# A change to a kernel

A Trainium2 kernel in raw Bass. Each change is traced through the code before it is run; then its result is given, and at the end why.

## The inputs

From the reference program:

~~~python
kernel_name = 'mk_adaln_d1_jaxref_r8_f7d8bc'
~~~

The reference program's inputs, by name, type and shape:

~~~text
L0_attn_x: float32 [16, 512, 128]
L0_attn_Win: float32 [128, 256]
L0_attn_bin_: float32 [256]
L0_attn_Bp: float32 [256, 16]
L0_attn_Cp: float32 [16, 256]
L0_attn_Dp: float32 [256]
L0_attn_Wout: float32 [256, 128]
L0_attn_bout: float32 [128]
L0_ffn_Wr: float32 [128, 8]
L0_ffn_br: float32 [8]
L0_ffn_W1: float32 [8, 128, 512]
L0_ffn_b1: float32 [8, 512]
L0_ffn_g1: float32 [8, 512]
L0_ffn_be1: float32 [8, 512]
L0_ffn_W2: float32 [8, 512, 128]
L0_ffn_b2: float32 [8, 128]
L0_ffn_g2: float32 [8, 128]
L0_ffn_be2: float32 [8, 128]
L0_c: float32 [16, 128]
L0_wmod: float32 [128, 768]
~~~

## The kernel

This version passes the check below. Parts that the changes do not touch are left out, as marked.

~~~python
from contextlib import ExitStack
import concourse.bass as bass
from concourse import mybir
def adaln_ssm_moe_kernel(nc, x_in, win_in, bin_in, bp_in, cp_in, dp_in, wout_in, bout_in, wr_in, br_in,
                         w1_in, b1_in, g1_in, be1_in, w2_in, b2_in, g2_in, be2_in, c_in, wmod_in, out):
    F32, F32R, BF16 = mybir.dt.float32, mybir.dt.float32r, mybir.dt.bfloat16
    I32, U32 = mybir.dt.int32, mybir.dt.uint32
    ALU = mybir.AluOpType
    ACT = mybir.ActivationFunctionType
    AX = mybir.AxisListType.X
    B, L, D = x_in.shape
    P = 128
    J = L // P
    T = B * L
    NT = T // P
    DI, NS = bp_in.shape
    CI = DI // P
    E, _, F = w1_in.shape
    CF = F // P
    TOPK = 2
    EPS = 1e-5
    DECAY = 0.9
    REGION = T + P
# ... lines 24 to 30 stand in the diff
    ROUND1 = (ROUND1_BATCHES * J * TOPK * P - E * (P - 1)) // P
    ROUND2 = EXPERT_TILES - ROUND1
    assert ROUND1 % 8 == 0 and GROUP_ENDS[-1] == B and max(ROUND1, ROUND2) <= P
    assert D == P and B % 8 == 0 and E * CF == 4 * J * TOPK
    x_v = x_in.rearrange("b l d -> (b l) d").rearrange("(n p) d -> p n d", p=P)
    out_v = out.rearrange("b l d -> (b l) d").rearrange("(n p) d -> p n d", p=P)
    rows_d = nc.dram_tensor("expert_rows", (SPARE + NSPARE * P, ROW), F32, kind="Internal").ap()
    results_d = nc.dram_tensor("expert_results", (TOPK * T, D), F32, kind="Internal").ap()
    results_v = results_d.rearrange("(n p k) d -> p n (k d)", p=P, k=TOPK)
# ... lines 40 to 42 left out
    with ExitStack() as ctx:
        def sb(name, shape, dt=F32):
            return ctx.enter_context(nc.sbuf_tensor(name, shape, dt))
        def sem(name):
            return ctx.enter_context(nc.semaphore(name))
        bank = [ctx.enter_context(nc.psum_tensor(f"bank{n}", [P, 512], F32)) for n in range(8)]
        X = sb("X", [P, NT, D])
        W1hi = sb("W1hi", [P, E, F], F32R)
        W1lo = sb("W1lo", [P, E, F], F32R)
        W2 = sb("W2", [P, E * CF, D])
        SLOTS = 8
        shifts = sb("shifts", [P, SLOTS, 3 * D])
        shifts_flat = shifts[:].rearrange("p n d -> p (n d)")
        gb_rows = sb("gb_rows", [P, B, D])
        win = sb("win", [P, DI])
# ... lines 58 to 64 stand in the diff
        dcol = sb("dcol", [P, CI])
        boutc = sb("boutc", [P, 1])
# ... lines 67 to 92 left out
        b1hi = sb("b1hi", [E, F], F32R)
        b1_parts = sb("b1_parts", [P, E, F], F32R)
# ... lines 95 to 101 stand in the diff
        eps = sb("eps", [P, 1])
        root_of_eps = sb("root_of_eps", [P, 1])
# ... lines 104 to 107 left out
        token = sb("token", [P, NT])
        padding = sb("padding", [P, ROW])
# ... lines 110 to 117 left out
        assert L == F
# ... lines 119 to 126 left out
        nm = [sb(f"nm_{q}", [P, 2 * J]) for q in range(2)]
        ve12, sq12, hv12, rs12, nm12 = [sb(f"{name}_12", [P, 2, J]) for name in ("ve", "sq", "hv", "rs", "nm")]
# ... lines 129 to 135 stand in the diff
        besti = [sb(f"besti_{q}", [P, J, 8], U32) for q in range(2)]
        hot = [sb(f"hot_{q}", [P, J, TOPK, E]) for q in range(2)]
        hots = [sb(f"hots_{q}", [P, J + 1, E], BF16) for q in range(2)]
        region = sb("region", [P, E], BF16)
        placed = [sb(f"placed_{q}", [P, J, TOPK, E]) for q in range(2)]
        slot = [sb(f"slot_{k}", [P, J, TOPK], I32) for k in range(RING)]
        GROUPS = len(GROUP_ENDS)
        EE = GROUPS * E
        cnt = sb("cnt", [P, EE])
        cnt_i = sb("cnt_i", [P, GROUPS, E], I32)
# ... lines 146 to 152 stand in the diff
        W1E = 2
        w1_raw = [shifts_flat[:, q * W1E * F:(q + 1) * W1E * F].rearrange("p (e f) -> p e f", e=W1E) for q in range(2)]
# ... lines 155 to 158 left out
        past = sb("past", [P, EE])
        hop = sb("hop", [P, EE])
        full = sb("full", [P, E + EE])
        own_turn = sb("own_turn", [P, 1])
        spread = sb("spread", [P, 2, P])
        tile_e = sb("tile_e", [P, EXPERT_TILES])
        experts = sb("experts", [P, EXPERT_TILES], I32)
        tile_row = sb("tile_row", [P, EXPERT_TILES], I32)
        hrow = [sb(f"hrow_{n}", [P, ROW])[:] for n in range(SLOTS)]
# ... lines 168 to 170 left out
        rT = h2T
# ... lines 172 to 180 left out
        vs = [wmod[:, (2 + n) * D:(3 + n) * D] for n in range(4)] + [sb(f"vs_{n}", [P, D])[:] for n in range(4, VS)]
        second_gains = [t[0:E, :] for t in vs[VS - 2:]]
# ... lines 183 to 189 stand in the diff
        EARLY = EXPERT_TILES // 8 + 1 - EARLY_TURN
        FIRST_COMBINED = 50
# ... lines 192 to 202 left out
        def tiles_for(b):
            return GROUP_ENDS[[b < end for end in GROUP_ENDS].index(True)] * J * TOPK + E - 1
# ... lines 205 to 243 left out
        small_loaded = sem("small_loaded")
# ... lines 245 to 255 left out
        gb_stored, gb_loaded, b1_stored = sem("gb_stored"), sem("gb_loaded"), sem("b1_stored")
        (n1_ready, t1_done, h1T_ready, xi0_done, xi1_done, xi0_ready, xi1_ready, z_done,
# ... lines 258 to 267 stand in the diff
        newton = [[sem(f"{what}{n}_ready") for what in ("sq", "hv", "rs")] for n in range(2)]
        cube_ready = sem("cube_ready")
        stats_ready, first_stats_ready, first_mv_ready = sem("stats_ready"), sem("first_stats_ready"), sem("first_mv_ready")
        rows_stored = [sem(f"rows_stored{k}") for k in range(RING)]
        sums_done, sums_copied, sums_stored, sums_loaded, w2_ready = (
            sem("sums_done"), sem("sums_copied"), sem("sums_stored"), sem("sums_loaded"), sem("w2_ready"))
        count_done, counts_ready, table_step, spread_ready, spread_done, table_ready, padding_stored = (
            sem("count_done"), sem("counts_ready"), sem("table_step"), sem("spread_ready"), sem("spread_done"),
            sem("table_ready"), sem("padding_stored"))
        hrow_loaded = [sem(f"hrow_loaded{n}") for n in range(SLOTS)]
        (t3_done, h3hi_ready, h3lo_ready, h_done, r_ready, tr_done, rT_ready, y_done, stf_ready, v0_ready, v_ready, sty_ready,
         vg_ready, vs_ready, y_ready, target_ready) = [sem(n) for n in (
             "t3_done", "h3hi_ready", "h3lo_ready", "h_done", "r_ready", "tr_done", "rT_ready", "y_done", "stf_ready", "v0_ready",
             "v_ready", "sty_ready", "vg_ready", "vs_ready", "y_ready", "target_ready")]
# ... lines 282 to 310 left out
        def run(step, first):
            for s in range(first, LAST1 + 1):
                step(s, s % 2, s // 2, s % RING)
# ... lines 314 to 318 left out
        def tiles(b):
            return bass.ds(b * J, J)
        @block.sync
        def _(sp):
# ... lines 323 to 326 left out
            sp.dma_start(win[:], win_in).then_inc(small_loaded, 16)
            sp.dma_start(wout[:], wout_in.rearrange("(c p) d -> p c d", p=P)).then_inc(small_loaded, 16)
            sp.dma_start(bp[:], bp_in.rearrange("(c p) s -> p c s", p=P)).then_inc(small_loaded, 16)
            sp.dma_start(cp[:], cp_in).then_inc(small_loaded, 16)
# ... lines 331 to 337 stand in the diff
            sp.dma_start(be1r[:], be1_in.rearrange("e (c p) -> (e c) p", p=P)).then_inc(gains_loaded, 16)
# ... lines 339 to 364 left out
            sp.dma_start(means[:, 0:E, :], sums_d[1:2].broadcast_to([P, E, D])).then_inc(sums_loaded, 16)
# ... lines 366 to 368 left out
            sp.dma_start(b1_parts[0:1, :, :].bitcast(F32), b1hi[:].bitcast(F32)).then_inc(b1_stored, 16)
            sp.dma_start(b1_parts[1:2, :, :].bitcast(F32), b1lo[:].bitcast(F32)).then_inc(b1_stored, 16)
            sp.wait_ge(dve_setup, SETUP_PADDING)
            for n in range(NSPARE):
                sp.dma_start(rows_d[SPARE + n * P:SPARE + (n + 1) * P, :], padding[:]).then_inc(spare_stored, 16)
# ... lines 374 to 382 left out
            row_of, expert_of = {}, {}
# ... lines 384 to 397 left out
            for k in range(RING):
                sp.wait_ge(rows_stored[k], stored(ROUND1_BATCHES, k))
            def load_rows(i, n):
                sp.dma_start(hrow[n], rows_d[bass.ds(row_of[i], P), :]).then_inc(hrow_loaded[n], 16)
            SHIFT_LAG = SLOTS // 2
            def load_shifts(i):
# ... lines 404 to 411 left out
                sp.dma_start(shift_rows[ring(i)], shifts_d[bass.ds(expert_of[i], 1), :].broadcast_to([P, 3 * D])).then_inc(shifts_loaded[shift_lane(i)], 16)
            def load_next(i):
                if i % AT_ONCE == 0:
                    load_row_numbers(i)
                sp.wait_ge(t3_done, i + 1 - SLOTS)
                sp.wait_ge(target_ready, i + 1 - SLOTS)
# ... lines 418 to 424 left out
            def store_padding(e):
# ... lines 426 to 431 left out
                sp.dma_start(rows_d[bass.ds(count_of[e] + e * REGION, P), :], padding[:]).then_inc(padding_stored, 16)
# ... lines 433 to 440 left out
            for k in range(RING):
                sp.wait_ge(rows_stored[k], stored(B, k))
# ... lines 443 to 446 left out
            def load_early(b):
# ... lines 448 to 451 left out
                sp.dma_start(early01[b % 2], results_v[:, tiles(b), :]).then_inc(early_loaded[b % 2], 16)
            def store_early(b):
                sp.wait_ge(early_out_ready, (b + 1) * J)
                sp.dma_start(out_v[:, tiles(b), :], X[:, tiles(b), :]).then_inc(out_stored, 16)
# ... lines 456 to 476 left out
            def load_late(b):
                results_of(tiles_for(b))
                sp.dma_start(late01[b], results_v[:, tiles(b), :]).then_inc(late_loaded[b], 16)
# ... lines 480 to 492 left out
            def store_late(b):
                sp.wait_ge(late_out_ready, b - EARLY + 1)
                sp.dma_start(out_v[:, tiles(b), :], X[:, tiles(b), :]).then_inc(out_stored, 16)
# ... lines 496 to 506 left out
        def _(pool):
            nc.gpsimd.iota(offs[:], pattern=[[1, P]], base=0, channel_multiplier=-1).then_inc(pool_consts, 1)
            nc.gpsimd.iota(iota_ei[:], pattern=[[1, E]], base=0, channel_multiplier=0).then_inc(pool_consts, 1)
            nc.gpsimd.iota(token_i[:], pattern=[[TOPK * P, NT]], base=0, channel_multiplier=TOPK).then_inc(pool_consts, 1)
# ... lines 511 to 514 left out
            for n in range(E // W1E):
                part = slice(n * W1E, (n + 1) * W1E)
                pool.wait_ge(w1_loaded[n % 2], n // 2 * 16 + 16)
                PIECES = 4
                width = F // PIECES
                for m in range(PIECES):
                    cut = slice(m * width, (m + 1) * width)
                    nc.gpsimd.tensor_copy(W1hi[:, part, cut], w1_raw[n % 2][:, :, cut]).then_inc(w1hi_ready, 1)
                for m in range(PIECES):
                    cut = slice(m * width, (m + 1) * width)
                    pool.wait_ge(w1hi_ready, n * PIECES + m + 1)
                    ins = nc.gpsimd.tensor_tensor(W1lo[:, part, cut], w1_raw[n % 2][:, :, cut], W1hi[:, part, cut], ALU.subtract)
                ins.then_inc(w1lo_ready, 1)
            def rows_of(b):
                pool.wait_ge(rows_ready, b + 1)
                pool.wait_ge(ids_ready, b + 1)
                pool.wait_ge(slot_ready, b + 1)
                pool.nop(nofuse=True)
# ... lines 533 to 539 stand in the diff
                    store_rows(q, n)
            def add_shift(i):
# ... lines 542 to 546 left out
            def store_results(i):
                k = ring(i)
                pool.wait_ge(target_ready, i + 1)
# ... lines 550 to 554 left out
                nc.gpsimd.indirect_dma_start(
                    out=results_d, out_offset=bass.IndirectOffsetOnAxis(ap=target[i % TARGETS][:], axis=0),
                    in_=y[k], in_offset=None, bounds_check=TOPK * T - 1, oob_is_err=False,
# ... lines 558 to 597 left out
        def _(act):
            act.wait_ge(c_loaded, 16)
# ... lines 600 to 606 stand in the diff
                act.wait_ge(dve_setup, SETUP_PADDING)
                nc.scalar.activation(b1hi[:], b1f[:], ACT.Copy).then_inc(act_setup, 1)
                nc.scalar.activation(onesr[:], onesf[:], ACT.Copy).then_inc(act_setup, 1)
# ... lines 610 to 615 left out
            def mixer_step(s, q, e, k):
# ... lines 617 to 621 left out
                if on(s - 2, B):
                    act.wait_ge(t2_done, s - 1)
                    nc.scalar.activation(h2T[q][:], bank[6][:], ACT.Identity, bias=mod[:, 3, bass.ds(s - 2, 1)],
                                         scale=mod[:, 4, bass.ds(s - 2, 1)]).then_inc(h2T_ready, 1)
# ... lines 626 to 640 left out
                if on(s - 2, B):
                    act.wait_ge(back_done, s - 1)
# ... lines 643 to 650 stand in the diff
                                         scale=mod[:, 2, bass.ds(s, 1)]).then_inc(mix_ready, 1)
                if on(s - 1, B):
                    normalise(s - 1, n2[1 - q], 0, rs[q], nm[q], range(J // 2, J)).then_inc(n2_ready, 1)
# ... lines 654 to 660 left out
            def early_y0g(b, j):
# ... lines 662 to 667 left out
                nc.scalar.activation(y0g[b % 2][:, j, :], early01[b % 2][:, j, 0:D], ACT.Copy,
# ... lines 669 to 676 left out
            def expert_step(s, n):
                q = n % 2
                if on(s + 1, EXPERT_TILES):
                    act.wait_ge(t3_done, s + 2)
                    nc.scalar.activation(h3hi[1 - q][:], bank[7 - q][:, 0:P], ACT.Copy).then_inc(h3hi_ready, 1)
# ... lines 682 to 691 left out
                if on(s - 1, EXPERT_TILES):
                    act.wait_ge(tr_done, s)
                    nc.scalar.activation(rT[1 - q][:], bank[3 * q][:], ACT.Copy).then_inc(rT_ready, 1)
                if on(s - 6, EXPERT_TILES) and not direct(s - 6):
# ... lines 696 to 699 left out
                    nc.scalar.activation(vs[(s - 6) % VS], vg[q][:], ACT.Copy, scale=rse[q][:, 1:2]).then_inc(vs_ready, 1)
# ... lines 701 to 711 left out
            def write_late(b):
                act.wait_ge(late_total_done, b - EARLY + 1)
                nc.scalar.activation(X[:, tiles(b), :], late_total[b], ACT.Copy).then_inc(late_out_ready, 1)
# ... lines 715 to 724 left out
        def _(dve):
            vec = nc.vector
            done = [0]
            def mark(ins):
                ins.then_inc(dve_setup, 1)
                done[0] += 1
            dve.wait_ge(pool_consts, 5)
            vec.tensor_scalar(ident[:], offs[:], 0.0, None, ALU.is_equal)
# ... lines 733 to 735 left out
            vec.tensor_copy(token[:], token_i[:])
            vec.tensor_scalar(own_tile[:], offs[:, 0:1], -1.0, None, ALU.mult)
            vec.memset(begin_row[:, EE:EE + 1], float(SPARE))
            vec.memset(hots[0][:, J, :], 0.0)
# ... lines 740 to 750 stand in the diff
            assert done[0] == SETUP_CT
            def first_mods():
# ... lines 753 to 757 left out
                mark(vec.tensor_scalar(mod[:, 4, :], m[:, 4, :], 1.0, None, ALU.add))
                assert done[0] == SETUP_MOD
                vec.tensor_scalar(mod_sign[:], m[:, 2, :], 0.0, 2.0, ALU.is_ge, ALU.mult)
                mark(vec.tensor_scalar(gb_sign[:], bank[4][0:B, D:2 * D], 0.0, 2.0, ALU.is_ge, ALU.mult))
                dve.wait_ge(dve_setup, 5)
                vec.tensor_scalar(mod_sign[:], mod_sign[:], -1.0, None, ALU.add)
                mark(vec.tensor_scalar(gb_sign[:], gb_sign[:], -1.0, None, ALU.add))
                dve.wait_ge(dve_setup, 6)
                vec.tensor_tensor(mod_abs[:], mod_sign[:], m[:, 2, :], ALU.mult)
                mark(vec.tensor_tensor(gb_abs[:], gb_sign[:], bank[4][0:B, D:2 * D], ALU.mult))
                dve.wait_ge(dve_setup, 7)
                vec.scalar_tensor_tensor(mod[:, 2, :], mod_abs[:], 0.25, mod_sign[:], ALU.max, ALU.mult)
                mark(vec.scalar_tensor_tensor(gb_raw[:], gb_abs[:], 0.25, gb_sign[:], ALU.max, ALU.mult))
                assert done[0] == SETUP_GB
            def gains_setup():
                dve.wait_ge(pe_setup, 4)
                vec.tensor_copy(g1T[:], bank[7][:, 0:E * CF])
                vec.tensor_scalar(be1_g1m[:, :, 1], bank[7][:, 0:E * CF], 1.0 / F, None, ALU.mult)
                mark(vec.tensor_copy(be1_g1m[:, :, 0], bank[7][:, E * CF:2 * E * CF]))
                assert done[0] == SETUP_SUMS
                dve.wait_ge(act_setup, 2)
                mark(vec.tensor_tensor(b1lo[:], b1f[:], b1hi[:], ALU.subtract))
# ... lines 780 to 782 left out
                dve.wait_ge(table_step, ticks[0])
            def table_step_done(ins):
# ... lines 785 to 791 stand in the diff
            def own_sums(parts):
                vec.tensor_reduce(own_e[:], past[:, 0:parts], axis=AX, op=ALU.add)
                table_step_done(vec.tensor_reduce(own_hop[:], hop[:, 0:parts], axis=AX, op=ALU.add))
            def own_first_row():
                table_step_done(vec.scalar_tensor_tensor(own_row[:], own_tile[:], float(P), own_hop[:], ALU.mult, ALU.add))
            def spread_out():
                vec.tensor_scalar(spread[:, 0, :], ident[:], own_e[:], None, ALU.mult)
                ins = vec.tensor_scalar(spread[:, 1, :], ident[:], own_row[:], None, ALU.mult)
                ins.then_inc(spread_ready, 1)
            def round1_table(s, m):
# ... lines 802 to 808 left out
                if n == 0:
                    table_step_done(vec.tensor_scalar(nt_i[:, 0:E], cnt_i[:, 0, :], P.bit_length() - 1, None, ALU.logical_shift_right))
# ... lines 811 to 829 left out
            def round2_table(n):
# ... lines 831 to 845 left out
                if n == 5:
                    vec.tensor_tensor(nt_f[:], full[:, E:E + EE], full[:, 0:EE], ALU.subtract)
                    table_step_done(vec.scalar_tensor_tensor(
                        begin_row[:, 0:EE].rearrange("p (g e) -> p g e", e=E), full[:, 0:EE].rearrange("p (g e) -> p g e", e=E), float(P),
                        base_e[:].rearrange("p (o e) -> p o e", o=1).broadcast_to([P, GROUPS, E]), ALU.mult, ALU.add))
                if n == 6:
                    table_step_done(vec.tensor_tensor(step_of[:], begin_row[:, 1:EE + 1], begin_row[:, 0:EE], ALU.subtract))
                if n == 7:
                    ends_of(EE)
                    table_step_done(vec.scalar_tensor_tensor(jump[:], nt_f[:], -float(P), step_of[:], ALU.mult, ALU.add))
                if n == 8:
                    passed(EE)
                if n == 9:
                    own_sums(EE)
                if n == 10:
                    vec.tensor_reduce(own_turn[:], past[:, E - 1:EE - E:E], axis=AX, op=ALU.add)
                    own_first_row()
                if n == 11:
                    vec.tensor_tensor(own_row[:], own_row[:], begin_row[:, 0:1], ALU.add)
                    table_step_done(vec.scalar_tensor_tensor(own_e[:], own_turn[:], -float(E), own_e[:], ALU.mult, ALU.add))
# ... lines 866 to 872 stand in the diff
            def first_stats(b, j):
# ... lines 874 to 888 left out
            def table_link(ins):
                table_step_done(ins)
# ... lines 891 to 907 left out
            def scale_w2(s, m):
                n = (s - W2_FROM) * W2_PIECES + m
                if 0 <= n < E * CF:
                    if n == 0:
                        dve.wait_ge(sums_loaded, 16)
                    ins = vec.scalar_tensor_tensor(W2[:, n:n + 1, :], W2[:, n:n + 1, :], g1T[:, n:n + 1],
# ... lines 914 to 922 left out
            def mixer_step(s, q, e, k):
                p = 1 - q
                both = slice(0 if on(s - 1, B) else J, 2 * J if on(s + 2, B) else J)
# ... lines 926 to 928 left out
                k3 = (k - 3) % RING
# ... lines 930 to 937 left out
                    copy_sums(0)
# ... lines 939 to 946 stand in the diff
                round1_table(s, 0)
                if on(c, B):
                    dve.wait_ge(logit_ready, c + 1)
                    dve.nop(nofuse=True)
                    for j in range(J):
                        ins = vec.max(best[:, c * J + j, :], logit[p][:, j, :])
                    ins.then_inc(best_ready, 1)
                scale_w2(s, 1)
                round1_table(s, 1)
                if on(c, B):
                    dve.wait_ge(best_ready, c + 1)
                    dve.nop(nofuse=True)
                    for j in range(J):
                        ins = vec.max_index(besti[p][:, j, :], best[:, c * J + j, :], logit[p][:, j, :])
# ... lines 961 to 963 left out
                if on(c, B):
                    dve.wait_ge(besti_ready, c + 1)
                    vec.tensor_tensor(
                        hot[p][:], iota_e[:].rearrange("p (a b e) -> p a b e", a=1, b=1).broadcast_to([P, J, TOPK, E]),
                        besti[p][:, :, 0:TOPK].rearrange("p j (k o) -> p j k o", o=1).broadcast_to([P, J, TOPK, E]),
# ... lines 969 to 975 stand in the diff
                    xa = X[:, tiles(a), :]
# ... lines 977 to 983 stand in the diff
                    for j in range(J):
# ... lines 985 to 1026 left out
                if any_norm:
# ... lines 1028 to 1030 left out
                    if on(s - 3, B):
                        dve.wait_ge(n2_ready, s - 2)
# ... lines 1033 to 1040 left out
                if on(c, B):
                    dve.wait_ge(rank_done, c + 1)
                    if c in GROUP_ENDS[:-1]:
                        vec.tensor_copy(cnt_i[:, GROUP_ENDS.index(c), :], bank[7][:, COUNTS])
# ... lines 1045 to 1051 stand in the diff
                    first_mv(s + 3)
                refine(0)
# ... lines 1054 to 1058 left out
                if on(c, B):
                    dve.wait_ge(placed_ready, c + 1)
                    with nc.allow_low_precision(reason="one whole number below 2**24 and zeros"):
                        vec.tensor_reduce(slot[k3][:], placed[p][:], axis=AX, op=ALU.add).then_inc(slot_ready, 1)
# ... lines 1063 to 1074 left out
            dve.wait_ge(small_loaded, 16 * 9)
# ... lines 1076 to 1079 left out
            mark(vec.tensor_reduce(ccol[:], cpT[:], axis=AX, op=ALU.add))
            dve.wait_ge(dve_setup, SETUP_GB + 2)
            vec.tensor_scalar(fcol[:], dcol[:], -DECAY, None, ALU.mult)
            mark(vec.tensor_tensor(ecol[:], ccol[:], dcol[:], ALU.add))
# ... lines 1084 to 1087 left out
            mark(ins)
# ... lines 1089 to 1093 left out
            dve.wait_ge(best_ready, B)
            vec.tensor_tensor(lead[:], best[:, :, 0], best[:, :, 1], ALU.subtract).then_inc(lead_ready, 1)
            dve.wait_ge(table_ready, 1)
            def target_of(i, n):
# ... lines 1098 to 1105 stand in the diff
                dve.wait_ge(rse_ready, i + 4)
                if last_user(i) is not None:
# ... lines 1108 to 1110 left out
            def expert_step(s, n):
                q, p = n % 2, 1 - n % 2
                if s == TABLE2_STEPS + 1:
                    dve.wait_ge(spread_done, 2)
# ... lines 1115 to 1117 left out
                if on(s - 3, EXPERT_TILES):
                    k3 = ring(s - 3)
# ... lines 1120 to 1122 left out
                    vec.scalar_tensor_tensor(wide(v0[p]), wide(bank[4 + p][:, 0:D]), rse[q][:, 0:1],
                                             wide(shift_rows[k3][:, 0:D]), ALU.mult, ALU.add).then_inc(v0_ready, 1)
# ... lines 1125 to 1172 left out
            def early_sum(b, j):
# ... lines 1174 to 1176 left out
                ins = vec.scalar_tensor_tensor(ysum[b % 2][:, j, :], early01[b % 2][:, j, D:2 * D],
                                               gate[:, 1, b * J + j:b * J + j + 1], y0g[b % 2][:, j, :], ALU.mult, ALU.add)
                ins.then_inc(early_sum_ready, 1)
            def late_sum(b, groups):
                for j in groups:
# ... lines 1182 to 1186 left out
                    ins = vec.scalar_tensor_tensor(ysum[b % 2][:, j, :], late01[b][:, j, D:2 * D],
# ... lines 1188 to 1208 left out
            for h in range(2):
# ... lines 1210 to 1213 left out
                vec.tensor_tensor(late_gb[LAST][:, part, :], ysum[LAST % 2][:, part, :],
                                  gb_rows[:, LAST:B, :].broadcast_to([P, HALF, D]), ALU.mult).then_inc(last_gb_ready, 1)
# ... lines 1216 to 1218 left out
        def _(pe):
            mm, tr = nc.tensor.matmul, nc.tensor.transpose
            pe.wait_ge(dve_setup, SETUP_PADDING)
            pe.wait_ge(act_setup, 1)
            tr(bank[0][:, 0:B], c_act[:], ident[0:B, 0:B]).then_inc(pe_setup, 1)
# ... lines 1224 to 1231 left out
            mm(bank[4][0:B, D:2 * D], cT[:], wmod[:, 5 * D:6 * D], start=True, stop=True).then_inc(pe_setup, 1)
            keep_busy(3)
            pe.wait_ge(small_loaded, 16 * 9)
# ... lines 1235 to 1238 left out
            def gains():
                pe.wait_ge(gains_loaded, 48)
                tr(bank[7][:, 0:E * CF], g1r[:], ident[0:E * CF, 0:E * CF])
                tr(bank[7][:, E * CF:2 * E * CF], be1r[:], ident[0:E * CF, 0:E * CF]).then_inc(pe_setup, 1)
# ... lines 1243 to 1253 left out
            def transpose_batch(to, of):
                for j in range(J):
                    ins = tr(bank[to][:, j * P:(j + 1) * P], of(j), ident[:])
                return ins
            def mixer_step(s, q, e, k):
                p = 1 - q
                if on(s, B):
                    pe.wait_ge(h1T_ready, s + 1)
                    mm(bank[1][:], win[:, 0:P], h1T[q][:], start=True, stop=True).then_inc(xi0_done, 1)
                    mm(bank[2][:], win[:, P:2 * P], h1T[q][:], start=True, stop=True).then_inc(xi1_done, 1)
# ... lines 1264 to 1266 left out
                if on(s - 2, B):
                    pe.wait_ge(n2_ready, s - 1)
                    if on(s - 3, B):
# ... lines 1270 to 1283 stand in the diff
                        mm(acc[:, j + 1:J, :], ones[:], hots[p][:, j:j + 1, :].broadcast_to([P, J - 1 - j, E]),
                           start=False, stop=False)
                    if on(s - 4, B):
                        pe.wait_ge(carry_ready, s - 3)
                    mm(acc, ones[:], hots[p][:, J:J + 1, :].broadcast_to([P, J, E]),
# ... lines 1289 to 1291 left out
                if on(s, B):
                    pe.wait_ge(xi0_ready, s + 1)
                    mm(bank[3][:], wz[:, 0, :], xi[q][:, 0, :], start=True, stop=False)
                    pe.wait_ge(xi1_ready, s + 1)
                    mm(bank[3][:], wz[:, 1, :], xi[q][:, 1, :], start=False, stop=False)
                    mm(bank[3][:, 1:L], wv[:, 0, :], xi[q][:, 0, 0:L - 1], start=False, stop=False)
                    mm(bank[3][:, 1:L], wv[:, 1, :], xi[q][:, 1, 0:L - 1], start=False, stop=True).then_inc(z_done, 1)
# ... lines 1299 to 1301 left out
                if on(s - 2, B):
                    pe.wait_ge(h2T_ready, s - 1)
# ... lines 1304 to 1312 stand in the diff
                if on(s - SUMS_FROM, E):
                    sums_of(s - SUMS_FROM)
            run(mixer_step, FIRST1)
            pe.wait_ge(carry_ready, B)
            pe.wait_ge(x1_ready, B)
            mm(bank[5][:, 0:E], ones[:], hots[B % 2][:, J, :], start=True, stop=True).then_inc(count_done, 1)
            pe.wait_ge(placed_ready, B)
            pe.wait_ge(rows_ready, B)
# ... lines 1321 to 1325 left out
            def load_expert(i):
                _, values = nc.values_load_multi_w_load_instructions(
                    experts[0:1, i:i + 1], engines=(mybir.EngineType.PE,), min_val=0, max_val=E - 1,
                    skip_runtime_bounds_check_because="a count of experts, cut off at E - 1")
                expert_of[i] = values[0]
            def expert_step(s, n):
                q, p = n % 2, 1 - n % 2
# ... lines 1333 to 1339 stand in the diff
                    pe.wait_ge(h3lo_ready, s + 1)
                    if on(s - 2, EXPERT_TILES):
                        pe.wait_ge(r_ready, s - 1)
                    mm(h, onesr[:], b1_parts[:, bass.ds(e, 1), :], start=True, stop=False)
                    mm(h, h3hi[q][:], W1hi[:, bass.ds(e, 1), :], start=False, stop=False)
                    mm(h, h3hi[q][:], W1lo[:, bass.ds(e, 1), :], start=False, stop=False)
                    mm(h, h3lo[q][:], W1hi[:, bass.ds(e, 1), :], start=False, stop=True).then_inc(h_done, 1)
                if on(s + 1, EXPERT_TILES):
                    load_expert(s + 1)
                if on(s - 1, EXPERT_TILES):
                    pe.wait_ge(r_ready, s)
                    for ch in range(CF):
                        ins = tr(bank[3 * q][:, ch * P:(ch + 1) * P], r[p][:, ch * P:(ch + 1) * P], ident[:])
                    ins.then_inc(tr_done, 1)
                if on(s - 2, EXPERT_TILES):
                    e2 = expert_of[s - 2]
                    acc = bank[4 + q][:, 0:D].rearrange("p (o d) -> p o d", o=1)
                    pe.wait_ge(rT_ready, s - 1)
                    if on(s - 4, EXPERT_TILES):
# ... lines 1359 to 1365 stand in the diff
                    ins.then_inc(y_done, 1)
# ... lines 1367 to 1371 left out
            for b in range(EARLY, LAST):
                mm(late_total[b], ident[:], X[:, tiles(b), :], start=True, stop=False)
            for b in range(EARLY, LAST):
                pe.wait_ge(late_gb_ready, b - EARLY + 1)
                mm(late_total[b], ident[:], late_gb[b], start=False, stop=True).then_inc(late_total_done, 1)
# ... lines 1377 to 1395 left out
~~~

## The check

Each version is built for the chip and then run in the instruction-level simulator with its race detector on. The run must end, and the outputs must be finite and agree with the reference within bounds. A version can fail by a data race, a semaphore race, a deadlock, NaN or inf, wrong values, a read of memory that it has not written, or a refusal by the build. The simulator fills memory that was never written with NaN and refuses most reads of bytes that still belong to an earlier tile.

## Change 1, to the kernel above

~~~diff
--- before.py
+++ after.py
@@ -24,7 +24,10 @@
     EXPERT_TILES = TOPK * NT + E - 1
     SPARE = E * REGION
     NSPARE = EXPERT_TILES - TOPK * NT
-    ROW = D + 2
+    TAGS = 2
+    ROW = TAGS + D
+    TOKEN, EXPERT, H = slice(0, 1), slice(1, 2), slice(TAGS, TAGS + D)
+    LOGITS = slice(TAGS + D, TAGS + D + E)
     NOWHERE = 65536.0
     ROUND1_BATCHES = 4
     GROUP_ENDS = (ROUND1_BATCHES, 7, 10, 13, 14, 15, 16)
@@ -58,7 +61,6 @@
         wout = sb("wout", [P, CI, D])
         wz = sb("wz", [P, CI, D])
         wv = sb("wv", [P, CI, D])
-        wr = sb("wr", [P, E])
         br = sb("br", [P, E])
         wmod = sb("wmod", [P, 6 * D])
         bcol = sb("bcol", [P, CI])
@@ -95,7 +97,9 @@
         onesr = sb("onesr", [P, P], F32R)
         onesf = sb("onesf", [P, P])
         offs = sb("offs", [P, P], I32)
-        ident = sb("ident", [P, P])
+        WIDE = P + E
+        ident_wr = sb("ident_wr", [P, WIDE])
+        ident, wr = ident_wr[:, 0:P], ident_wr[:, P:WIDE]
         before = sb("before", [P, P], BF16)
         ones = sb("ones", [P, P], BF16)
         decay = sb("decay", [P, L])
@@ -129,7 +133,7 @@
         n2 = [sb(f"n2_{q}", [P, J, D]) for q in range(2)]
         h2T = [sb(f"h2T_{q}", [P, L]) for q in range(2)]
         RING = 5
-        rows_ring = sb("rows_ring", [P, RING, J, ROW])
+        rows_ring = sb("rows_ring", [P, RING, J, TAGS + WIDE])
         rows = [rows_ring[:, k, :, :] for k in range(RING)]
         logit = [sb(f"logit_{q}", [P, J, E]) for q in range(2)]
         best = sb("best", [P, NT, 8])
@@ -146,7 +150,6 @@
         nt_i = sb("nt_i", [P, EE], I32)
         nt_f = sb("nt_f", [P, EE])
         ends = sb("ends", [P, EE])
-        ones_e = sb("ones_e", [P, EE])
         jump = sb("jump", [P, EE])
         step_of = sb("step_of", [P, EE])
         begin_row = sb("begin_row", [P, EE + 1])
@@ -183,7 +186,11 @@
         TARGETS = 32
         target = [sb(f"target_{n}", [P, 1], I32) for n in range(TARGETS)]
         gate = sb("gate", [P, TOPK, NT])
-        COUNTS = slice(2 * J * E, 2 * J * E + E)
+        ACC = slice(WIDE, WIDE + J * E)
+        COUNTS = slice(WIDE + J * E, WIDE + J * E + E)
+        TABLE = WIDE + J * E + E
+        back = bank[6][:, 0:(J - 1) * WIDE].rearrange("p (j c) -> p j c", c=WIDE)
+        back_last = bank[7][:, 0:WIDE].rearrange("p (j c) -> p j c", c=WIDE)
         y0g = n1
         ysum = n2
         EARLY_TURN = 6
@@ -258,10 +265,10 @@
          scan_ready, mix_ready, mix_done) = [sem(n) for n in (
              "n1_ready", "t1_done", "h1T_ready", "xi0_done", "xi1_done", "xi0_ready", "xi1_ready", "z_done",
              "scan_ready", "mix_ready", "mix_done")]
-        (x1_ready, n2_ready, t2_done, h2T_ready, back_done, logit_done, rows_ready, logit_ready, best_ready,
+        (x1_ready, n2_ready, t2_done, h2T_ready, back_done, rows_ready, logit_ready, best_ready,
          besti_ready, hot_ready, hots_ready, carry_ready, rank_done, placed_ready, slot_ready,
          ids_ready) = [sem(n) for n in (
-             "x1_ready", "n2_ready", "t2_done", "h2T_ready", "back_done", "logit_done", "rows_ready", "logit_ready",
+             "x1_ready", "n2_ready", "t2_done", "h2T_ready", "back_done", "rows_ready", "logit_ready",
              "best_ready", "besti_ready", "hot_ready", "hots_ready", "carry_ready", "rank_done",
              "placed_ready", "slot_ready", "ids_ready")]
         mv_ready, ve_ready, guess_ready, nm_ready = [sem(n) for n in ("mv_ready", "ve_ready", "guess_ready", "nm_ready")]
@@ -331,7 +338,7 @@
             sp.dma_start(bcol[:], bin_in.rearrange("(c p) -> p c", p=P), allow_slow_non_contiguous=True).then_inc(small_loaded, 16)
             sp.dma_start(dcol[:], dp_in.rearrange("(c p) -> p c", p=P), allow_slow_non_contiguous=True).then_inc(small_loaded, 16)
             sp.dma_start(boutc[:], bout_in.rearrange("(p o) -> p o", o=1), allow_slow_non_contiguous=True).then_inc(small_loaded, 16)
-            sp.dma_start(wr[:], wr_in).then_inc(small_loaded, 16)
+            sp.dma_start(wr, wr_in).then_inc(small_loaded, 16)
             sp.dma_start(br[:], br_in.rearrange("(o e) -> o e", o=1).broadcast_to([P, E])).then_inc(small_loaded, 16)
             sp.dma_start(X[:, J:NX, :], x_v[:, J:NX, :]).then_inc(x_loaded[0], 16)
             sp.dma_start(g1r[:], g1_in.rearrange("e (c p) -> (e c) p", p=P)).then_inc(gains_loaded, 16)
@@ -533,7 +540,7 @@
             def store_rows(q, n):
                 nc.gpsimd.indirect_dma_start(
                     out=rows_d, out_offset=bass.IndirectOffsetOnAxis(ap=slot[q][:, n // TOPK, n % TOPK:n % TOPK + 1], axis=0),
-                    in_=rows[q][:, n // TOPK, :], in_offset=None).then_inc(rows_stored[q], 16)
+                    in_=rows[q][:, n // TOPK, 0:ROW], in_offset=None).then_inc(rows_stored[q], 16)
             def store_batch(b, q):
                 rows_of(b)
                 for n in range(J * TOPK):
@@ -600,7 +607,7 @@
             nc.scalar.activation(c_act[:], c_sb[:], ACT.Silu).then_inc(act_setup, 1)
             act.wait_ge(dve_setup, SETUP_PADDING)
             for e in range(E):
-                ins = nc.scalar.activation(b1_parts[:, e, :], padding[:, 0:1].broadcast_to([P, F]), ACT.Copy)
+                ins = nc.scalar.activation(b1_parts[:, e, :], padding[:, TAGS:TAGS + 1].broadcast_to([P, F]), ACT.Copy)
             ins.then_inc(b1_zeroed, 1)
             def split_b1():
                 act.wait_ge(gains_loaded, 48)
@@ -643,8 +650,8 @@
                     k2 = (k - 2) % RING
                     if on(s - 2 - RING, B):
                         act.wait_ge(rows_stored[k2], stored(s - 2, k2))
-                    nc.scalar.activation(rows[k2][:, :, 0:D], bank[6][:].rearrange("p (j d) -> p j d", j=J),
-                                         ACT.Copy).then_inc(rows_ready, 1)
+                    nc.scalar.activation(rows[k2][:, 0:J - 1, TAGS:], back, ACT.Copy)
+                    nc.scalar.activation(rows[k2][:, J - 1:J, TAGS:], back_last, ACT.Copy).then_inc(rows_ready, 1)
                 if on(s, B):
                     act.wait_ge(scan_ready, s + 1)
                     nc.scalar.activation(mixT[q][:], scan[q][:], ACT.Identity, bias=ga_bout[:, bass.ds(s, 1)],
@@ -740,11 +747,10 @@
             vec.tensor_scalar(region[0:P // 2, :], iota_ei[0:P // 2, :], float(REGION // P - 1), None, ALU.mult)
             vec.tensor_scalar(region[P // 2:P, :], iota_ei[P // 2:P, :], float(REGION // P + 1), None, ALU.mult)
             vec.memset(onesf[:], 1.0)
-            vec.memset(ones_e[:], 1.0)
             vec.memset(eps[:], EPS)
             mark(vec.memset(padding[:], 0.0))
             dve.wait_ge(dve_setup, 1)
-            mark(vec.memset(padding[:, D:D + 1], NOWHERE))
+            mark(vec.memset(padding[:, TOKEN], NOWHERE))
             assert done[0] == SETUP_PADDING
             dve.wait_ge(pe_setup, 1)
             mark(vec.tensor_copy(cT[:], bank[0][:, 0:B]))
@@ -785,7 +791,7 @@
                 ins.then_inc(table_step, 1)
                 ticks[0] += 1
             def ends_of(parts):
-                table_step_done(vec.tensor_tensor_scan(ends[:, 0:parts], ones_e[:, 0:parts], nt_f[:, 0:parts], 0.0, ALU.mult, ALU.add))
+                table_step_done(vec.tensor_tensor_scan(ends[:, 0:parts], onesf[:, 0:parts], nt_f[:, 0:parts], 0.0, ALU.mult, ALU.add))
             def passed(parts):
                 vec.tensor_scalar(past[:, 0:parts], ends[:, 0:parts], own_tile[:], None, ALU.is_le)
                 table_step_done(vec.scalar_tensor_tensor(hop[:, 0:parts], ends[:, 0:parts], own_tile[:], jump[:, 0:parts], ALU.is_le, ALU.mult))
@@ -866,7 +872,7 @@
                 if n == 12:
                     spread_out()
             def write_table(of, begin, end):
-                tile_of, row_of = of[:, P:P + end - begin], of[:, 2 * P:2 * P + end - begin]
+                tile_of, row_of = of[:, TABLE:TABLE + end - begin], of[:, TABLE + P:TABLE + P + end - begin]
                 vec.tensor_copy(tile_e[:, begin:end], tile_of)
                 vec.tensor_scalar(experts[:, begin:end], tile_of, float(E - 1), None, ALU.min)
                 vec.tensor_scalar(tile_row[:, begin:end], row_of, 0.0, float(SPARE + (NSPARE - 1) * P), ALU.max, ALU.min).then_inc(table_ready, 1)
@@ -939,8 +945,8 @@
                 if s == SUMS_FROM + E:
                     copy_sums(1)
                 if on(c, B):
-                    dve.wait_ge(logit_done, c + 1)
-                    vec.tensor_tensor(logit[p][:], bank[7][:, 0:J * E].rearrange("p (j e) -> p j e", j=J),
+                    dve.wait_ge(rows_ready, c + 1)
+                    vec.tensor_tensor(logit[p][:], rows[k3][:, :, LOGITS],
                                       br[:].rearrange("p (o e) -> p o e", o=1).broadcast_to([P, J, E]),
                                       ALU.add).then_inc(logit_ready, 1)
                 scale_w2(s, 0)
@@ -969,7 +975,7 @@
                         ALU.is_equal).then_inc(hot_ready, 1)
                     if on(c - RING, B):
                         dve.wait_ge(rows_stored[k3], stored(c, k3))
-                    vec.tensor_copy(rows[k3][:, :, D], token[:, tiles(c)])
+                    vec.tensor_copy(rows[k3][:, :, 0], token[:, tiles(c)])
                     dve.wait_ge(hot_ready, c + 1)
                     vec.tensor_tensor(hots[p][:, 0:J, :], hot[p][:, :, 0, :], hot[p][:, :, 1, :], ALU.add).then_inc(hots_ready, 1)
                 if on(a, B):
@@ -977,7 +983,7 @@
                     dve.wait_ge(mix_done, s)
                     vec.tensor_tensor(xa, xa, bank[5][:].rearrange("p (j d) -> p j d", j=J), ALU.add).then_inc(x1_ready, 1)
                 if on(c, B):
-                    vec.tensor_copy(rows[k3][:, :, D + 1], besti[p][:, :, 0]).then_inc(ids_ready, 1)
+                    vec.tensor_copy(rows[k3][:, :, 1], besti[p][:, :, 0]).then_inc(ids_ready, 1)
                 if on(a, B):
                     dve.wait_ge(x1_ready, s)
                     dve.nop(nofuse=True)
@@ -1045,7 +1051,7 @@
                     if c == TABLE1_WRITTEN:
                         write_table(bank[7], 0, ROUND1)
                     vec.tensor_tensor(placed[p][:], hot[p][:],
-                                      bank[7][:, J * E:2 * J * E].rearrange("p (j o e) -> p j o e", j=J, o=1)
+                                      bank[7][:, ACC].rearrange("p (j o e) -> p j o e", j=J, o=1)
                                       .broadcast_to([P, J, TOPK, E]), ALU.mult).then_inc(placed_ready, 1)
                 cube()
                 if following:
@@ -1098,8 +1104,8 @@
                 dve.wait_ge(hrow_loaded[n], (i + SLOTS - n) * (16 // SLOTS))
                 if i >= TARGETS:
                     dve.wait_ge(results_stored[pair(i - TARGETS)], 16 * pair_uses(i - TARGETS))
-                vec.tensor_scalar(target[i % TARGETS][:], hrow[n][:, D + 1:D + 2], tile_e[:, i:i + 1],
-                                  hrow[n][:, D:D + 1], ALU.not_equal, ALU.add).then_inc(target_ready, 1)
+                vec.tensor_scalar(target[i % TARGETS][:], hrow[n][:, EXPERT], tile_e[:, i:i + 1],
+                                  hrow[n][:, TOKEN], ALU.not_equal, ALU.add).then_inc(target_ready, 1)
             def last_y(i, p):
                 k = ring(i)
                 dve.wait_ge(vg_ready, i + 1)
@@ -1270,14 +1276,14 @@
                         pe.wait_ge(rows_ready, s - 2)
                     transpose_batch(6, lambda j: n2[q][:, j, :]).then_inc(t2_done, 1)
                 if on(s - 3, B):
-                    acc = bank[7][:, J * E:2 * J * E].rearrange("p (j e) -> p j e", j=J)
+                    acc = bank[7][:, ACC].rearrange("p (j e) -> p j e", j=J)
                     pe.wait_ge(hots_ready, s - 2)
                     if isinstance(s, int) and s - 3 in GROUP_ENDS[:-1]:
                         pe.wait_ge(carry_ready, s - 3)
                         mm(bank[7][:, COUNTS], ones[:], hots[p][:, J, :], start=True, stop=True)
                     if isinstance(s, int) and s - 3 == TABLE1_WRITTEN:
                         pe.wait_ge(spread_ready, 1)
-                        mm(bank[7][:, P:3 * P], onesf[:], spread[:].rearrange("p t i -> p (t i)"), start=True, stop=True).then_inc(spread_done, 1)
+                        mm(bank[7][:, TABLE:TABLE + 2 * P], onesf[:], spread[:].rearrange("p t i -> p (t i)"), start=True, stop=True).then_inc(spread_done, 1)
                     mm(acc, before[:], hots[p][:, 0:J, :], start=True, stop=False)
                     mm(acc, ones[:], region[:].rearrange("p (o e) -> p o e", o=1).broadcast_to([P, J, E]), start=False, stop=False)
                     for j in range(J - 1):
@@ -1304,9 +1310,9 @@
                     if on(s - 3, B):
                         pe.wait_ge(placed_ready, s - 2)
                     for j in range(J):
-                        ins = mm(bank[7][:, j * E:(j + 1) * E], h2T[q][:, j * P:(j + 1) * P], wr[:], start=True, stop=True)
-                    ins.then_inc(logit_done, 1)
-                    transpose_batch(6, lambda j: h2T[q][:, j * P:(j + 1) * P]).then_inc(back_done, 1)
+                        ins = mm(back[:, j, :] if j < J - 1 else back_last[:, 0, :], h2T[q][:, j * P:(j + 1) * P], ident_wr[:],
+                                 start=True, stop=True)
+                    ins.then_inc(back_done, 1)
                 if isinstance(s, int) and s == -1:
                     gains()
                     keep_busy(3)
@@ -1333,7 +1339,7 @@
                 if on(s + 1, EXPERT_TILES):
                     row_slot = (n + 1) % SLOTS
                     pe.wait_ge(hrow_loaded[row_slot], (s + 1 + SLOTS - row_slot) * (16 // SLOTS))
-                    tr(bank[6 + p][:, 0:P], hrow[row_slot][:, 0:D], ident[:]).then_inc(t3_done, 1)
+                    tr(bank[6 + p][:, 0:P], hrow[row_slot][:, H], ident[:]).then_inc(t3_done, 1)
                 if on(s, EXPERT_TILES):
                     e = expert_of[s]
                     h = bank[1 + q][:].rearrange("p (o f) -> p o f", o=1)
@@ -1359,7 +1365,7 @@
                         pe.wait_ge(v0_ready, s - 3)
                     if s == TABLE2_STEPS:
                         pe.wait_ge(spread_ready, 2)
-                        mm(bank[5][:, P:3 * P], onesf[:], spread[:].rearrange("p t i -> p (t i)"), start=True, stop=True).then_inc(spread_done, 1)
+                        mm(bank[5][:, TABLE:TABLE + 2 * P], onesf[:], spread[:].rearrange("p t i -> p (t i)"), start=True, stop=True).then_inc(spread_done, 1)
                     for ch in range(CF):
                         ins = mm(acc, rT[q][:, ch * P:(ch + 1) * P], W2[:, bass.ds(e2 * CF + ch, 1), :],
                                  start=(ch == 0), stop=(ch == CF - 1))
~~~

### Trace

1. The hunks, in order.
- ROW becomes TAGS + D = 130, with TOKEN 0:1, EXPERT 1:2, H 2:130, LOGITS 130:138.
- `wr` is dropped as a tensor. `ident_wr` is [P, WIDE], and `ident`, `wr` are views of it.
- `rows_ring` widens to TAGS + WIDE columns. `ones_e` is dropped.
- ACC, COUNTS, TABLE are redefined in bank 7 (and bank 5 for TABLE). `back` lies in bank 6, `back_last` in bank 7.
- Semaphore `logit_done` is removed. The `wr` load targets the view.
- `store_rows` sends 0:ROW. `b1_parts` zeroing reads padding column TAGS.
- ACT copies `back` and `back_last` in two instructions, the second incrementing `rows_ready`.
- NOWHERE goes to padding TOKEN. The scan reads `onesf`. `write_table` offsets move.
- DVE takes logits from `rows[k3]` after `rows_ready`. Token and expert go to columns 0 and 1.
- `placed`, the rank group and table matmuls use the new offsets.
- PE replaces four logit matmuls and four transposes with four 136-column matmuls.
- The expert transpose reads H, and `target_of` reads EXPERT and TOKEN.

2. Sizes. L == F gives CF = J, so E*CF == 4*J*TOPK gives E = 8. A bank of 512 viewed as J by D gives J = 4. B = 16 and NT = 64. WIDE = 136. `back` covers bank 6 columns 0:408, pieces at 0, 136, 272, all inside 512. `back_last` is bank 7 0:136, ACC 136:168, COUNTS 168:176, TABLE 176, table matmul 176:432. EXPERT_TILES = 135, ROUND1 = 3080 // 128 = 24, ROUND2 = 111. The last `row_of` column is 176 + 128 + 111 = 415, below 432. No overlaps in bank 7. In bank 5 the table is above `acc` at 0:128.

3. Shapes of the new matmul. Stationary `h2T[q][:, j*P:(j+1)*P]` is [128, 128], moving `ident_wr[:]` is [128, 136], both fp32 in SBUF. The output is h2 for 128 tokens in columns 0:128 and logits in 128:136. The ACT copy of [P, 3, 136] into `rows[k2][:, 0:3, 2:138]` matches, as does [P, 1, 136] for j = 3. LOGITS 130:138 is 2 + 128 onward, which is right.

4. Does every `start=True` in a shared bank spoil another group? The Trainium skill's PSUM page says it clears bits and not data over the bank. In bank 6 each group is one matmul, so nothing accumulates later. In bank 7 the rank group runs from `start=True` to its last matmul before `back_last` is issued, and COUNTS and TABLE matmuls are single and come before it. No open group is broken.

5. Who writes `ident_wr` before PE reads it? DVE writes `ident` before SETUP_PADDING, which PE waits for. The DMA into `wr` still increments `small_loaded`; the number of those DMAs is unchanged, and PE waits for 16 * 9. The bytes are disjoint, so DVE and the DMA do not race. `ident[:]` and `ident[0:B, 0:B]` slice a view, as `shifts_flat` and `rows` views are sliced elsewhere.

6. Bank 6 ordering, first trip s = 2: PE transposes into bank 6 and increments `t2_done`; ACT reads it and increments `h2T_ready` to 1; PE waits 1, then writes `back`. ACT waits `back_done` 1, set on the fourth matmul. The skill says matmuls finish in program order, so the three earlier ones have landed. At s = 3 the transposes wait `rows_ready` 1. Could the first ACT copy still be reading? ACT is strict FIFO and the increment sits on the second copy, the same form as the `b1_parts` loop. It is ordered.

7. Bank 7 now has an ACT reader. Could DVE read bank 7 at that moment? At middle s = 8 PE waits `placed_ready` 6, the last printed DVE read of bank 7 for batch 5, before writing `back_last`. Counts copy and `write_table` precede `placed` on DVE. The next DVE read is for batch 6 after `rank_done` 7. That rank group waits `hots_ready` 7, which follows hot, besti, best and logit of batch 6, and logit waits `rows_ready` 7. So ACT has finished before PE writes bank 7 again and before DVE reads it.

8. Last trip: batch 15 has its rank at s = 18, when on(s - 2, B) is false and the `rows_ready` wait in the transposes is absent. `hots_ready` 16 still carries `rows_ready` 16 through the logit chain. COUNTS and table matmuls also come after the `hots_ready` wait. After the loop PE waits `placed_ready` and `rows_ready` at B before using banks 6 and 7 for experts.

9. Gains use bank 7 0:64 at s = -1, and the first mixer write there, at s = 2, formerly covered only 0:32. Is the read of 32:64 ordered? The three DVE reads are consecutive and the mark is on the last, so an order covering the first and a later DVE increment covers all. The exact placement of `gains_setup` is left out. The bank itself was already written at s = 2.

10. The removed `logit_done` wait: does `rows_ready` create a cycle? DVE step s waits batch s - 3 from ACT step s - 1. That needs PE's back of step s - 1, which needs `placed_ready` s - 3 from DVE step s - 1, and `rows_stored` for batch s - 8, fed by DVE step s - 5. The ACT copy stands before its `scan_ready` wait. No printed link reaches DVE step s; ACT's left-out lines before the copy are not visible.

11. Row slot reuse. ACT overwrites LOGITS of batch c when writing c + 5, after `rows_stored`. Pool issued those stores after `slot_ready` c + 1, which DVE signals after its logit read. So the write after read is ordered. DVE writes columns 0 and 1 only, ACT 2:138: disjoint. The token write keeps its `rows_stored` wait.

12. Layout consumers. `in_` is 130 contiguous values against a row of 130. Padding is 0 except column 0 = 65536; `b1_parts` reads column 2, which is 0. In `target_of`, expert column 1 is compared with `tile_e` and token column 0 added, as formerly D + 1 and D. The transpose reads 2:130. All agree.

13. `onesf` is 128 wide, the scan needs at most EE = 56; DVE sets it to 1.0 in setup. Growth in SBUF is 640 - 224 = 416 bytes a partition; the total cannot be formed.

14. The riskiest new access is ACT's read of `back_last` in bank 7. It is closed by `pe.wait_ge(placed_ready, s - 2)` before the write and by the chain from `dve.wait_ge(rows_ready, c + 1)` to `hots_ready` after it. No fault is found in the printed lines; remaining doubt lies in left-out users of the buffers. The forecast is that it passes.

Verdict before the run: it passes the check (chance of passing: 86 in 100).

### Result

The version passed the check. It also gave the right result on a Trainium2 chip.

## Why change 1 passed

A near version failed with a data race:

~~~text
PsumBankConflict: PSUM bank conflict (core 0): Activation READ(bank6) and the earlier DVE READ(bank6) both use PSUM bank 6, partitions 0-31, and nothing orders them: the earlier instruction is DVE instruction #153 and engine Activation is only synchronized with DVE instructions through #151.
Prior Instruction I-7105 : DVE TensorTensor wait:S[back_done]>=1 out=[dt.float32@logit_0_set:[[32, 128], [1, 24]]] in=[dt.float32@bank6_set+128:[[512, 128], [136, 3], [1, 8]], dt.float32@br_set:[[8, 128], [0, 3], [1, 8]]] op=AluOpType.add 
[cut]
~~~

From that version to this one (the hunks that bear on the fault; 9 others are left out):

~~~diff
--- before.py
+++ after.py
@@ -25,5 +25,8 @@
     SPARE = E * REGION
     NSPARE = EXPERT_TILES - TOPK * NT
-    ROW = D + 2
+    TAGS = 2
+    ROW = TAGS + D
+    TOKEN, EXPERT, H = slice(0, 1), slice(1, 2), slice(TAGS, TAGS + D)
+    LOGITS = slice(TAGS + D, TAGS + D + E)
     NOWHERE = 65536.0
     ROUND1_BATCHES = 4
@@ -131,5 +134,5 @@
         h2T = [sb(f"h2T_{q}", [P, L]) for q in range(2)]
         RING = 5
-        rows_ring = sb("rows_ring", [P, RING, J, ROW])
+        rows_ring = sb("rows_ring", [P, RING, J, TAGS + WIDE])
         rows = [rows_ring[:, k, :, :] for k in range(RING)]
         logit = [sb(f"logit_{q}", [P, J, E]) for q in range(2)]
@@ -649,6 +651,6 @@
                     if on(s - 2 - RING, B):
                         act.wait_ge(rows_stored[k2], stored(s - 2, k2))
-                    nc.scalar.activation(rows[k2][:, 0:J - 1, 0:D], back[:, :, 0:D], ACT.Copy)
-                    nc.scalar.activation(rows[k2][:, J - 1:J, 0:D], back_last[:, :, 0:D], ACT.Copy).then_inc(rows_ready, 1)
+                    nc.scalar.activation(rows[k2][:, 0:J - 1, TAGS:], back, ACT.Copy)
+                    nc.scalar.activation(rows[k2][:, J - 1:J, TAGS:], back_last, ACT.Copy).then_inc(rows_ready, 1)
                 if on(s, B):
                     act.wait_ge(scan_ready, s + 1)
@@ -945,9 +946,8 @@
                     copy_sums(1)
                 if on(c, B):
-                    dve.wait_ge(back_done, c + 1)
-                    vec.tensor_tensor(logit[p][:, 0:J - 1, :], back[:, :, D:WIDE],
-                                      br[:].rearrange("p (o e) -> p o e", o=1).broadcast_to([P, J - 1, E]), ALU.add)
-                    vec.tensor_tensor(logit[p][:, J - 1:J, :], back_last[:, :, D:WIDE],
-                                      br[:].rearrange("p (o e) -> p o e", o=1), ALU.add).then_inc(logit_ready, 1)
+                    dve.wait_ge(rows_ready, c + 1)
+                    vec.tensor_tensor(logit[p][:], rows[k3][:, :, LOGITS],
+                                      br[:].rearrange("p (o e) -> p o e", o=1).broadcast_to([P, J, E]),
+                                      ALU.add).then_inc(logit_ready, 1)
                 scale_w2(s, 0)
                 round1_table(s, 0)
~~~

ACT and DVE both consume the fused `ident_wr` product, 128 h2 columns and 8 logit columns per tile, so the likeliest break was two engines reading one PSUM bank together. The PSUM page states the rule that decides it: two engines on one bank and quadrant collide, two reads included. The message applies it.

In the near version DVE waited `back_done` and read `back[:, :, D:WIDE]`, while ACT, as its lines show, copied `back[:, :, 0:D]` from the same bank 6. Both followed PE, neither followed the other. The message says so: DVE #153 has `wait:S[back_done]>=1`, and Activation is synchronized with DVE only through #151.

Here ACT alone reads the product. It copies all 136 columns to `rows[k2][:, 0:J - 1, TAGS:]` and the last tile from `back_last`, with `rows_ready` on the second copy. DVE takes `dve.wait_ge(rows_ready, c + 1)` and reads `rows[k3][:, :, LOGITS]` in SBUF.

Bank 7 still has readers on both engines, in turn: PE waits `placed_ready` before writing `back_last`, and the next rank group waits `hots_ready`, which follows the logit read and so `rows_ready`.

The kernel before the change was protected by separate banks: ACT copied bank 6, DVE added from bank 7.

The trace in hindsight. Step 7 decided it: it followed bank 7 through `placed_ready`, `rows_ready` and `hots_ready`. Step 6 ordered bank 6 between PE and ACT but did not ask whether DVE still reads it, the exact pair of the near version; the moved logit read in steps 7 and 11 closes that only indirectly.

Step 2 is false at "The last `row_of` column is 176 + 128 + 111 = 415": 415 is the exclusive end, the last column is 414. Nothing hangs on it.

Steps 9 and 10 rested partly on left-out lines, the place of `gains_setup` and ACT's lines before the copy; step 4 on the unprinted end of the rank group; step 13 could form no total. The passing check settles space, and order and deadlock in the simulator; the chip run gave the right result.

To carry over. When matmul outputs for two consumers are fused into one PSUM bank, check that the two reading engines are ordered with each other as well as with PE, since read against read on a bank and quadrant collides.
